# A change to a kernel

A Trainium2 kernel in raw Bass for eight cores. Each change is traced through the code before it is run; then its result is given, and at the end why.

## The inputs

From the reference program:

~~~python
kernel_name = 'mk_seq_postln_d1_jaxref_2048_8da6fa'
~~~

The reference program's inputs, by name, type and shape, before any split over the cores:

~~~text
L0_attn_x: float32 [8, 4096, 2048]
L0_attn_wq: float32 [2048, 2048]
L0_attn_wk: float32 [2048, 2048]
L0_attn_wv: float32 [2048, 2048]
L0_attn_wu: float32 [2048, 2048]
L0_attn_wo: float32 [2048, 2048]
L0_ffn_sim_matrix: float32 [2048, 16]
L0_ffn_gates: float32 [16]
L0_ffn_q_proj: float32 [16, 2048, 128]
L0_ffn_k_proj: float32 [16, 2048, 128]
L0_ffn_v_proj: float32 [16, 2048, 128]
L0_ffn_o_proj: float32 [16, 128, 2048]
~~~

## The kernel

This version passes the check below. Parts that the changes do not touch are left out, as marked.

~~~python
import contextlib
import math
import numpy as np
import ml_dtypes
import concourse.bass as bass
import concourse.mybir as mybir
from concourse.bass_utils import run_bass_kernel_spmd
F32 = mybir.dt.float32
BF16 = mybir.dt.bfloat16
AF = mybir.ActivationFunctionType
ALU = mybir.AluOpType
AX = mybir.AxisListType
L = 4096
D = 2048
NCH = 16
NH = 16
E = 16
NT = 32
ISC = 1.0 / math.sqrt(128.0)
NEG = -1.0e9
def fmap(ap):
    return ap.rearrange("(j p) n -> p j n", p=128)
def build_program():
    nc = bass.Bass("TRN2", target_bir_lowering=False,
                   dynamic_dma_scratch_size=16384)
    x_fm = nc.dram_tensor("x_fm", [D, L], F32, kind="ExternalInput").ap()
    wT = {k: nc.dram_tensor(k, [D, D], F32, kind="ExternalInput").ap()
          for k in ["wqT", "wkT", "wvT", "wuT", "woT"]}
    pallh = {k: nc.dram_tensor(k, [D, D], F32, kind="ExternalInput").ap()
             for k in ["pallq", "pallk", "pallv"]}
    oproj_h = nc.dram_tensor("oprojh", [128, E, D], F32,
                             kind="ExternalInput").ap()
    sim_h = nc.dram_tensor("sim", [D, E], F32, kind="ExternalInput").ap()
    gates_h = nc.dram_tensor("gates", [E, 1], F32, kind="ExternalInput").ap()
    z_fm = nc.dram_tensor("z_fm", [D, L], F32, kind="ExternalOutput").ap()
    xbf_s = nc.dram_tensor("xbf_s", [8, 128, NCH, 512], BF16,
                           kind="Internal").ap()
    oub_s = nc.dram_tensor("oub_s", [8, 128, NH, 512], BF16,
                           kind="Internal").ap()
    ybf_s = nc.dram_tensor("ybf_s", [8, 128, NCH, 512], BF16,
                           kind="Internal").ap()
    y32_s = nc.dram_tensor("y32_s", [D, L], F32, kind="Internal").ap()
    w3_s = nc.dram_tensor("w3_s", [80, L], BF16, kind="Internal").ap()
# ... lines 44 to 68 left out
    A = contextlib.ExitStack()
    with A:
        sem = lambda n: A.enter_context(nc.semaphore(n))
        A.enter_context(nc.sbuf_tensor("fence", [128, 106000], BF16))
        top = [16512]
        def at(name, shape, dt=F32, off=None):
            size = 4 if dt == F32 else 2
            for n in shape[1:]:
                size *= n
            size = (size + 31) // 32 * 32
            if off is None:
                off = top[0]
            top[0] = off + size
            return nc.alloc_sbuf_tensor_at(name, shape, dt, offset=off)
# ... lines 83 to 85 left out
        ones128 = at("ones128", [128, 128], BF16)
# ... lines 87 to 90 left out
        bm = at("bm", [128, 128])
# ... lines 92 to 103 left out
        top[0] = rt16_off + 1280
# ... lines 105 to 107 left out
        mid_off = ar0_off + 65536
# ... lines 109 to 156 left out
        ostg = [at("ostg_0", [128, D], off=ar0_off + 49152),
                at("ostg_1", [128, D], off=ar0_off + 57344),
                at("ostg_2", [128, D], off=hi_off + 16384)]
        top[0] = hi_off + 32768
        wstage = at("wstage", [128, 8, 128], BF16)
        accf1 = at("accf1", [128, 128])
        accf2 = at("accf2", [128, 128])
        assert top[0] <= top_off
        rstd = at("rstd", [128, 512], off=mid_off + 8192)
        aoN = at("aoN", [128, 512])
        invL = at("invL", [128, 512])
        a2 = at("a2", [128, 20, 512], off=ar1_off)
        waoT_0 = at("waoT_0", [128, E, 512], BF16)
        w3 = at("w3", [80, L], BF16)
        waoT_1 = at("waoT_1", [128, E, 512], BF16, off=hi_off)
        ys = at("ys", [128, 4, 512])
        asq = at("asq", [128, 2, 512], BF16)
        pt = at("pt", [128, 6, 512], BF16)
        m2 = at("m2", [128, 512], BF16)
        mx = at("mx", [128, 4, 8])
        negm = at("negm", [128, 4])
        sel3 = at("sel3", [80, E, 128], BF16)
        assert top[0] <= top_off
        with nc.psum_tensor("p0a", [1, 16], F32) as p0a, \
                nc.psum_tensor("p0b", [128, 16], F32) as p0b, \
                nc.psum_tensor("p0c", [128, 16], F32) as p0c:
            pass
        with nc.psum_tensor("pKV", [128, 1024], F32) as pKV, \
                nc.psum_tensor("pP", [128, 3, 1024], F32) as pP:
            pass
        with nc.psum_tensor("pN", [128, 2, 512], F32) as pN, \
                nc.psum_tensor("pQU", [128, 4, 512], F32) as pQU, \
                nc.psum_tensor("pO", [128, 2, 512], F32) as pO:
            pass
        with nc.psum_tensor("pX", [128, 4, 32], F32) as pX:
            pass
        with nc.psum_tensor("pBS", [128, 512], F32) as pBS:
            pass
        with nc.psum_tensor("pXw", [16, 512], F32) as pXw, \
                nc.psum_tensor("pR", [128, 512], F32) as pR, \
                nc.psum_tensor("pW", [128, 4, 512], F32) as pW, \
                nc.psum_tensor("pS1", [128, 512], F32) as pS1, \
                nc.psum_tensor("pS2", [128, 512], F32) as pS2:
            pass
        with nc.psum_tensor("pE0", [128, 1024], F32) as pE0, \
                nc.psum_tensor("pE1", [128, 1024], F32) as pE1, \
                nc.psum_tensor("pE2", [128, 1024], F32) as pE2, \
                nc.psum_tensor("pT3", [128, 512], BF16) as pT3:
            pass
        pPE = [pE1, pE2, pE0]
        with nc.psum_tensor("pAO", [128, 512], F32) as pAO, \
                nc.psum_tensor("pL", [128, 512], F32) as pL, \
                nc.psum_tensor("pO2", [128, 2, 512], F32) as pO2, \
                nc.psum_tensor("pSS", [128, 512], F32) as pSS, \
                nc.psum_tensor("pM", [128, 512], F32) as pM, \
                nc.psum_tensor("pS", [128, 2, 512], F32) as pS:
            pass
        def load_arena(e, arena, src, done):
            for g in range(4):
                e.dma_start(arena[:, 4 * g:4 * g + 4, :],
                            fmap(src)[:, 4 * g:4 * g + 4, :]
                            ).then_inc(done, 16)
# ... lines 219 to 222 left out
        def sp_setup(e):
            for dst, src in [
                    (selg[:], selg_h[:]), (bm[:], bm_h[:]),
                    (simn[:, :, 0:16],
                     sim_h.rearrange("(a p) b -> p a b", p=128)),
                    (sigG[:], gates_h.rearrange("e o -> o e")),
                    (o1x128[:], o1x128_h[:]), (constv[:], cv_h[:]),
                    (identb[:], identb_h[:]), (identf[:], identf_h[:]),
                    (causal[:], causal_h[:])]:
                e.dma_start(dst, src).then_inc(s_const, 16)
# ... lines 233 to 268 left out
        def ac_setup(e):
            e.wait_ge(s_const, 144)
            e.activation(sigG[:], sigG[:], AF.Exp,
                         scale=-1.0).then_inc(s_p0s, 1)
            e.wait_ge(s_p0p, 1)
            e.activation(simbc[0:1, :], p0a[:], AF.Sqrt).then_inc(s_p0s, 1)
        def pe_setup(e):
# ... lines 276 to 281 left out
            e.matmul(p0b[:], o1x128[:], simbc[0:1, :], start=True,
                     stop=True).then_inc(s_p0p, 1)
            e.matmul(p0c[:], o1x128[:], sigG[:], start=True,
                     stop=True).then_inc(s_p0p, 1)
            e.wait_ge(s_p0v, 8)
            for j in range(NCH):
# ... lines 288 to 291 left out
            e.matmul(p0b[:], o1x128[:], negcs[:], start=True,
                     stop=True).then_inc(s_p0p, 1)
            e.wait_ge(s_p0v, 12)
        s_kx = [sem(f"k0_and_x0_loaded{g}") for g in range(4)]
# ... lines 296 to 314 left out
        use_of = {ug: i for i, ug in enumerate(uses)}
        def load_half(e, dst, src, c0, g, done):
            e.dma_start(dst[:, 4 * g:4 * g + 4, :],
                        fmap(src)[:, 4 * g:4 * g + 4, c0:c0 + 1024]
                        ).then_inc(done, 16)
        def wait_x(e, q):
            if q == 0:
                return
            if q < 8:
                e.wait_ge(s_xa[q % 2], 64 * ((q + 1) // 2))
            else:
                e.wait_ge(s_xl[q % 2], 16 * ((q - 8) // 2 + 1))
        def wait_chunk_done(e, q):
            if q < 16:
                e.wait_ge(s_vp, 4 * q + 4)
            else:
                e.wait_ge(s_u, 8 * (q - 15))
        def po_kv(e):
            def load_x(q):
                if q >= 2:
                    wait_chunk_done(e, q - 2)
                    e.wait_ge(s_xst[q % 2], 16 * (q // 2))
                for g in range(4):
                    e.dma_start(xb[:, q % 2, 4 * g:4 * g + 4, :],
                                fmap(x_fm)[:, 4 * g:4 * g + 4,
                                           q * 512:(q + 1) * 512]
                                ).then_inc(s_xa[q % 2], 16)
# ... lines 342 to 375 left out
        def load_xb(e, q):
            t = q % 8
            wait_chunk_done(e, q - 2)
            if q < 10:
                e.wait_ge(s_xst[t % 2], 64)
            e.dma_start(xb[:, q % 2, :, :], xbf_s[t]
                        ).then_inc(s_xl[q % 2], 16)
        def sp_kv(e):
            for t in range(8):
                if t == 0:
                    for g in range(4):
                        e.wait_ge(s_kx[g], 32)
                else:
                    wait_x(e, t)
                e.dma_start(xbf_s[t], xb[:, t % 2, :, :]
                            ).then_inc(s_xst[t % 2], 16)
            for q in range(8, 17):
                load_xb(e, q)
        def pe_kv(e):
            def slot(kind, G):
                return pP[:, use_of[kind, G] % 3, :]
            def wait_slot(kind, G):
                u = use_of[kind, G]
                if u >= 3:
                    k0, G0 = uses[u - 3]
                    e.wait_ge(s_kev if k0 == "K" else s_vev, G0 + 1)
            def project(kind, G, j0, j1):
                w = (ar0a, ar0b, ar1a, ar1b)[2 * (G // 32) + (kind == "V")]
# ... lines 404 to 412 left out
                if j1 == NCH:
                    mm.then_inc(s_kp if kind == "K" else s_vp, 1)
            def kv(G):
                e.wait_ge(s_kev, G + 1)
# ... lines 417 to 450 left out
        def ac_kv(e):
            def cast_kv(p):
                e.wait_ge(s_kvmm, 32 * p + 32)
                e.activation(
                    KVb[:, 8 * p:8 * p + 8, :].rearrange("p a b -> p (a b)"),
                    pKV[:], AF.Copy).then_inc(s_kvb, 1)
            for G in range(64):
                if G == 33:
# ... lines 459 to 462 left out
                e.activation(ktm[:, G % 3, :], pP[:, use_of["K", G] % 3, :],
                             AF.Relu, scale=ISC).then_inc(s_kev, 1)
            cast_kv(1)
        def ve_kv(e):
            for G in range(64):
                e.wait_ge(s_vp, G + 1)
                if G >= 3:
                    e.wait_ge(s_kvmm, G - 2)
                e.tensor_copy(vtmr[:, G % 3, :],
                              pP[:, use_of["V", G] % 3, :]
                              ).then_inc(s_vev, 1)
# ... lines 474 to 483 left out
        def pe_qu(e):
            def o_product(hc, s):
                x = 8 * hc + s
                e.wait_ge(s_qev, x + 1)
                if x >= 2:
                    e.wait_ge(s_vb, x - 1)
                e.matmul(pO[:, s % 2, :], KVb[:, 8 * (hc // 8) + s, :],
                         qsb[:, s % 2, :], start=True,
                         stop=True).then_inc(s_o, 1)
            def norm(hc, s):
                x = 8 * hc + s
                e.wait_ge(s_osq, x + 1)
                if x >= 2:
                    e.wait_ge(s_iv, x - 1)
                else:
                    e.wait_ge(s_kvb, 2)
                e.matmul(pN[:, s % 2, :], ones128[:], osq[:, s % 2, :],
                         start=True, stop=True).then_inc(s_n, 1)
            for hc in range(16):
                wQ, wU = (ar0a, ar0b) if hc < 8 else (ar1a, ar1b)
# ... lines 504 to 509 left out
                for grp in range(16):
                    s = grp % 8
                    u = 16 * hc + grp
                    if u >= 4:
                        h0, g0 = (u - 4) // 16, (u - 4) % 16
                        e.wait_ge(s_qev if g0 < 8 else s_uev,
                                  8 * h0 + g0 % 8 + 1)
                    w = wQ if grp < 8 else wU
                    for j in range(NCH):
# ... lines 519 to 524 left out
                        elif j == 13 and 1 <= grp <= 8:
                            norm(hc, grp - 1)
                    mm.then_inc(s_q if grp < 8 else s_u, 1)
        def ac_qu(e):
            def relu(hc, s):
                x = 8 * hc + s
                e.wait_ge(s_q, x + 1)
                if x >= 2:
                    e.wait_ge(s_o, x - 1)
                e.activation(qsb[:, s % 2, :],
                             pQU[:, (16 * hc + s) % 4, :], AF.Relu,
                             scale=ISC).then_inc(s_qev, 1)
            def square(hc, s):
                x = 8 * hc + s
                e.wait_ge(s_o, x + 1)
                if x >= 2:
                    e.wait_ge(s_n, x - 1)
                e.activation(osq[:, s % 2, :], pO[:, s % 2, :],
                             AF.Square).then_inc(s_osq, 1)
            def inverse(hc, s):
                x = 8 * hc + s
                e.wait_ge(s_iv, x + 1)
                e.activation(inv[:, s % 2, :], inv[:, s % 2, :],
                             AF.Ln).then_inc(s_inv, 1)
                e.wait_ge(s_inv, 2 * x + 1)
                e.activation(inv[:, s % 2, :], inv[:, s % 2, :], AF.Exp,
                             scale=-0.5).then_inc(s_inv, 1)
            def silu(hc, s):
                x = 8 * hc + s
                e.wait_ge(s_u, x + 1)
                if x >= 2:
                    e.wait_ge(s_vo, x - 1)
                e.activation(uf[:, x % 2, :],
                             pQU[:, (16 * hc + 8 + s) % 4, :],
                             AF.Silu).then_inc(s_uev, 1)
# ... lines 560 to 570 left out
        def ve_qu(e):
            def clamp(hc, s):
                x = 8 * hc + s
                e.wait_ge(s_n, x + 1)
                e.tensor_scalar(inv[:, s % 2, :], pN[:, s % 2, :],
                                1.0 / 128.0, 1e-24, ALU.mult,
                                ALU.max).then_inc(s_iv, 1)
            def scale(hc, s):
                x = 8 * hc + s
                e.wait_ge(s_inv, 2 * x + 2)
                e.tensor_tensor(osb[:, s, :], pO[:, s % 2, :],
                                inv[:, s % 2, :],
                                ALU.mult).then_inc(s_vb, 1)
            def gate(hc, s):
                x = 8 * hc + s
                e.wait_ge(s_vb, x + 1)
                e.wait_ge(s_uev, x + 1)
                if x >= 4:
                    e.wait_ge(s_ost[x // 2 % 2], 16 * (x // 4))
                e.tensor_tensor(oust[:, x % 4, :], osb[:, s, :],
                                uf[:, x % 2, :], ALU.mult
                                ).then_inc(s_vo, 1)
# ... lines 593 to 599 left out
            def store(p):
                hc, s = p // 4, 2 * (p % 4)
                e.wait_ge(s_vo, 2 * p + 2)
                h = 8 * (hc // 8) + s
                e.dma_start(oub_s[hc % 8][:, h:h + 2, :],
                            oust[:, 2 * (p % 2):2 * (p % 2) + 2, :]
                            ).then_inc(s_ost[p % 2], 16)
# ... lines 607 to 641 left out
        NVU = 27
        WTE = 5
# ... lines 644 to 652 left out
        steps_before = [0]
# ... lines 654 to 657 left out
        def wait_y_stored(e, c):
            for g in range(4 * c, 4 * c + 4):
                e.wait_ge(s_ybs[g % 5], 32 * (g // 5 + 1))
# ... lines 661 to 691 left out
        def sp_first_ou(e):
            wait_chunk_done(e, 30)
            for i in range(2):
                e.wait_ge(s_ost[i], 16 * 18)
            e.dma_start(ou_0[:], oub_s[0]).then_inc(s_oul[0], 16)
        def sp_wo(e):
            def load_ou(c):
                if c == 1:
                    for i in range(2):
                        e.wait_ge(s_ost[i], 512)
                else:
                    e.wait_ge(s_wg, 16 * (c - 1))
                e.dma_start(ou[c % 2][:], oub_s[c]
                            ).then_inc(s_oul[c % 2], 16)
            def load_x(n):
                t, s = n // 16, n % 16
                if n >= 4:
                    e.wait_ge(s_av, n - 3)
                e.dma_start(
                    xs[:, n % 4, :],
                    x_fm[s * 128:(s + 1) * 128, t * 512:(t + 1) * 512]
                ).then_inc(s_xp[n % 4], 16)
            def store_y(m):
                c, p = m // 8, m % 8
                e.wait_ge(s_ln, 2 * m + 2)
                e.dma_start(
                    fmap(y32_s)[:, 2 * p:2 * p + 2,
                                c * 512:(c + 1) * 512],
                    abuf[:, (2 * m) % 20:(2 * m) % 20 + 2, :]
                ).then_inc(s_yst[m // 2 % 5], 16)
            def store_w(p):
                e.wait_ge(s_wte, 5 * p + 5)
                e.dma_start(w3_s[:, p * 512:(p + 1) * 512],
                            w3r[:]).then_inc(s_wts, 16)
# ... lines 726 to 742 left out
        def pe_wo(e):
# ... lines 744 to 765 left out
            def means(p):
                e.wait_ge(s_rc, p + 1)
                if p > 0:
                    e.wait_ge(s_mm1, 2 * p)
                e.matmul(pS1[:], bm[:], r128[:], start=True,
                         stop=True).then_inc(s_bm, 1)
                e.wait_ge(s_s2, p + 1)
                if p > 0:
                    e.wait_ge(s_wte, WTE * p)
                e.matmul(pBS[:], bm[:], s2c[:], start=True,
                         stop=True).then_inc(s_bs, 1)
            def ltrans(p):
                e.wait_ge(s_var, p + 1)
                for u in range(4):
                    us = slice(u * 128, (u + 1) * 128)
                    e.matmul(pX[:, u, 0:16], r128[:, us], selg[:],
                             start=True, stop=True)
                for u in range(4):
                    us = slice(u * 128, (u + 1) * 128)
                    mm = e.matmul(pX[:, u, 16:17], vb1[0:1, us],
                                  onesf[0:1, :], start=True, stop=True)
                mm.then_inc(s_tt, 1)
            def wtrans(p):
                e.wait_ge(s_vu, NVU * p + 27)
                for u in range(4):
                    mm = e.transpose(pXw[:, u * 128:(u + 1) * 128],
                                     wrt[:, 4 * p + u, :], identf[:])
                mm.then_inc(s_wtp, 1)
# ... lines 794 to 823 left out
        def ac_wo(e):
            def square(n):
                e.wait_ge(s_av, n + 1)
                if n >= 5:
                    e.wait_ge(s_st, (n - 5) // 4 + 1)
                e.activation(asq1[:, n % 5, :], abuf[:, n % 20, :],
                             AF.Square).then_inc(s_sq, 1)
            def square_sums(p):
                e.wait_ge(s_st, 4 * p + 4)
                if p > 0:
                    e.wait_ge(s_bs, p)
                e.activation(s2c[:], pS2[:], AF.Copy).then_inc(s_s2, 1)
            def mean(p):
                e.wait_ge(s_bm, p + 1)
                if p > 0:
                    e.wait_ge(s_ln, 16 * p)
                    e.wait_ge(s_var, p)
                e.activation(mu1[:], pS1[:], AF.Copy).then_inc(s_mm1, 1)
                e.activation(musq1[:], pS1[:],
                             AF.Square).then_inc(s_mm1, 1)
            def rsqrt(p):
                e.wait_ge(s_var, p + 1)
                e.activation(rs1[:], vb1[:], AF.Ln,
                             bias=constv[:, 0:1]).then_inc(s_rt, 1)
                e.wait_ge(s_rt, 2 * p + 1)
                e.activation(rs1[:], rs1[:], AF.Exp,
                             scale=-0.5).then_inc(s_rt, 1)
            def tokens(p):
                e.wait_ge(s_vu, NVU * p + 2)
                e.activation(rtk[:, 2, :], rtk[:, 0, :], AF.Ln,
                             bias=constv[:, 0:1]).then_inc(s_tk, 1)
                e.activation(rtk[:, 3, :], rtk[:, 1, :], AF.Ln,
                             scale=float(D)).then_inc(s_tk, 1)
                e.wait_ge(s_tk, 4 * p + 2)
                e.activation(rtk[:, 2, :], rtk[:, 2, :], AF.Exp,
                             scale=-0.5).then_inc(s_tk, 1)
                e.activation(rtk[:, 3, :], rtk[:, 3, :], AF.Exp,
                             scale=0.5).then_inc(s_tk, 1)
            def rexp(p):
                e.wait_ge(s_vu, NVU * p + 23)
                e.activation(rt16[:, 0, :], rt16[:, 3, :],
                             AF.Exp).then_inc(s_ex, 1)
# ... lines 866 to 888 left out
        def ve_wo(e):
            def add_res(n):
                e.wait_ge(s_wg, n + 1)
                e.wait_ge(s_xp[n % 4], 16 * (n // 4 + 1))
                if n >= 20:
                    g = n // 4
                    e.wait_ge(s_yst[g % 5], 32 * (g // 5))
                    e.wait_ge(s_ybs[g % 5], 32 * (g // 5))
                e.tensor_tensor(abuf[:, n % 20, :], pW[:, n % 4, :],
                                xs[:, n % 4, :], ALU.add).then_inc(s_av, 1)
            def variance(p):
                e.wait_ge(s_lg, 4 * p + 4)
                if p > 0:
                    e.wait_ge(s_tt, p)
                    e.wait_ge(s_rt, 2 * p)
                e.tensor_copy(r128[:], pR[:]).then_inc(s_rc, 1)
                e.wait_ge(s_mm1, 2 * p + 2)
                e.wait_ge(s_bs, p + 1)
                e.tensor_tensor(vb1[:], pBS[:], musq1[:],
                                ALU.subtract).then_inc(s_var, 1)
# ... lines 909 to 926 left out
            def tokens(p):
                e.wait_ge(s_tt, p + 1)
                v0 = pX[:, :, 16:17].rearrange("p a o -> p (a o)")
                e.tensor_copy(rtk[:, 0, :], v0).then_inc(s_vu, 1)
                e.tensor_single_scalar(rtk[:, 1, :], v0, 1e-36,
                                       ALU.max).then_inc(s_vu, 1)
# ... lines 933 to 994 left out
            def route2(p):
                n = NVU * p + 7
                e.wait_ge(s_ex, p + 1)
                e.reduce_sum(col(0), d3(0), axis=AX.X).then_inc(s_vu, 1)
                e.wait_ge(s_vu, n + 17)
                e.reciprocal(rtc[:, 0:4], rtc[:, 0:4]).then_inc(s_vu, 1)
                e.tensor_tensor(d3(2), d3(0), d3(1),
                                ALU.mult).then_inc(s_vu, 1)
                e.wait_ge(s_vu, n + 19)
                e.tensor_tensor(wrt[:, 4 * p:4 * p + 4, :], d3(2), bcc(0),
                                ALU.mult).then_inc(s_vu, 1)
# ... lines 1006 to 1060 left out
        s_mixs = sem("mix_step")
# ... lines 1062 to 1065 left out
        def wpart(pi, hf, j, nn):
            if pi == 0:
                return (ar1b, ar1a)[hf][:, j, nn * 512:(nn + 1) * 512]
            c0 = hf * 1024 + nn * 512
            return (arena0 if pi == 1 else arena1)[:, j, c0:c0 + 512]
        def po_mix(e):
            load_arena(e, arena0, pallh["pallk"], s_pk)
            e.wait_ge(s_pe, first_of[1])
            load_arena(e, arena1, pallh["pallv"], s_pv)
        def ac_mix(e):
            e.wait_ge(s_pe, first_of[2])
            e.wait_ge(s_t3, 8)
            for h in range(E):
                if h >= 3:
                    e.wait_ge(s_oc, stage_user[h] + 1)
                e.dma_start(ostg[stage_of[h]][:], oproj_h[:, h, :]
                            ).then_inc(s_op[stage_of[h]], 16)
        def sp_mix(e):
            for i in range(3, len(seq)):
                load_y(e, i)
        def steps_of_tile(pi, g):
            x = max(x for x, it in enumerate(items)
                    if it[1] == pi and it[2] == g)
            return steps_before[x + 1]
        def mix_item(e, x, between=None):
# ... lines 1091 to 1102 left out
            if x in trans_at:
                k = trans_at[x]
                src = qtm if k < 8 else ktm2
                e.wait_ge(s_mixs,
                          steps_of_tile(k // 8, 4 * (k % 8) + 3))
                if k > 0:
# ... lines 1109 to 1115 left out
            if x >= 3:
                e.wait_ge(s_mixs, steps_before[x - 3] + 1)
            for j in range(NCH):
                if j == 4 and between:
# ... lines 1120 to 1128 left out
        def pe_mix(e):
            for x in range(2, len(items)):
                mix_item(e, x)
        def mix(e, x):
# ... lines 1133 to 1144 left out
            if x > 0:
                e.wait_ge(s_mixs, n)
            e.tensor_tensor(
                wstage[:, :, :],
# ... lines 1149 to 1151 left out
                .broadcast_to([128, 8, 128]),
                ALU.mult).then_inc(s_mixs, 1)
            e.wait_ge(s_mixs, n + 1)
            e.reduce_sum(
                acc.rearrange("p (b o) -> p b o", o=1),
                wstage[:, :, :].rearrange("p a b -> p b a"),
                axis=AX.X).then_inc(s_mixs, 1)
            if hf:
                e.wait_ge(s_mixs, n + 2)
                e.tensor_tensor(accf2[:], accf2[:], part,
                                ALU.add).then_inc(s_mixs, 1)
                e.wait_ge(s_mixs, n + 3)
                e.tensor_copy(dst[:, g, :], accf2[:]).then_inc(s_mixs, 1)
            if pi == 2 and hf and g >= 16:
                h = g - 16
# ... lines 1167 to 1180 left out
        def ve_mix(e):
            for x in range(4, len(items)):
                mix(e, x)
        s_m2z = sem("shift_rows_zeroed")
        s_w3 = sem("w_rows_loaded")
        s_wb = sem("w_broadcast")
        s_yl = [sem(f"y_block_loaded{i}") for i in range(4)]
        s_s1 = sem("scores_for_max")
        s_mx = sem("block_max")
        s_nm = sem("negmax_ready")
        s_mt = sem("negmax_rows")
        s_hi = sem("shift_row_step")
        s_sT = sem("scores_t")
        s_exp = sem("probs_t")
        s_pva = sem("pv_accumulated")
        s_il = sem("inverse_sum_step")
        s_an = sem("ao_normalized")
        s_wa = sem("wao_pair_scaled")
        s_o2 = sem("out_block")
        s_vq = sem("out_block_added")
        s_sq2 = sem("out_block_squared")
        s_ss = sem("out_sumsq")
        s_rs = sem("out_rstd_step")
        s_vz = sem("ln2_step")
        s_zst = [sem(f"z_stored{i}") for i in range(10)]
        SLOTS = 16
        def waoT(c):
            return waoT_1 if c % 2 else waoT_0
        def c0(T):
            return 2 * T * (T + 1)
        def p1_slot(T, b):
            return b * 5 // (4 * (T + 1))
        def p2_slot(T, kb):
            return 6 + kb * 5 // (4 * (T + 1))
        def q_off(T, kb):
            return max(0, kb - 4 * T) * 128
        def spread(n):
            return [(j + 1) * 16 // (n + 1) for j in range(n)]
        WP = [2, 3, 4, 4, 3]
        wp0 = [0, 2, 5, 9, 13]
        norm_at = [2, 4, 6, 7, 8, 9, 10, 11]
        def sp_out(e):
            def load_y(n):
                if n >= 128:
                    return
                t, s = n // 16, n % 16
                if n >= 4:
                    e.wait_ge(s_vq, n - 3)
                e.dma_start(
                    ys[:, n % 4, :],
                    y32_s[s * 128:(s + 1) * 128, t * 512:(t + 1) * 512]
                ).then_inc(s_yl[n % 4], 16)
            e.wait_ge(s_wts, 128)
            e.wait_ge(s_pe, len(items))
            e.wait_ge(s_mixs, steps_before[-1])
            e.wait_ge(s_oc, 16)
            e.dma_start(w3[:], w3_s).then_inc(s_w3, 16)
# ... lines 1238 to 1245 left out
        def po_out(e):
            for c in range(8):
                for p in range(8):
                    m = 8 * c + p
                    e.wait_ge(s_vz, m + 1)
                    e.dma_start(
                        fmap(z_fm)[:, 2 * p:2 * p + 2,
                                   c * 512:(c + 1) * 512],
                        a2[:, (2 * m) % 20:(2 * m) % 20 + 2, :]
                    ).then_inc(s_zst[m % 10], 16)
            for i in range(10):
                e.wait_ge(s_zst[i], 16 * ((64 - i + 9) // 10))
        def pe_out(e):
            def wait_bank(T, k):
                prev, n1 = k - 2, 4 * (T + 1)
                if prev < 0:
                    if T > 0:
                        e.wait_ge(s_wa, 16 * T + prev + 1)
                elif prev < n1:
                    e.wait_ge(s_mx, c0(T) + prev + 1)
                else:
                    e.wait_ge(s_exp, c0(T) + prev - n1 + 1)
            def max_block(T, b):
                u, kb = b // (T + 1), b % (T + 1)
                i = 4 * T + u
                N = 512 if kb < T else (u + 1) * 128
# ... lines 1272 to 1274 left out
                mm = e.matmul(pS[:, b % 2, 0:N],
                              qfm[:, i * 128:(i + 1) * 128],
                              kfm[:, kb * 512:kb * 512 + N],
                              start=True, stop=(kb < T))
                if kb == T:
                    mm = e.matmul(pS[:, b % 2, N - 128:N], identb[:],
                                  causal[:], start=False, stop=True)
                mm.then_inc(s_s1, 1)
            def shift_rows(T):
                e.wait_ge(s_nm, T + 1)
                for u in range(4):
                    mm = e.matmul(pM[0:1, u * 128:(u + 1) * 128],
                                  negm[:, u:u + 1], identf[:],
                                  start=True, stop=True)
                mm.then_inc(s_mt, 1)
            def st_block(T, kb):
                n1 = 4 * (T + 1)
                q0 = q_off(T, kb)
                wait_bank(T, n1 + kb)
                if kb == 0:
                    e.wait_ge(s_hi, 2 * T + 2)
                dst = pS[:, (n1 + kb) % 2, :]
                e.matmul(dst[:, q0:512], kfm[:, kb * 128:(kb + 1) * 128],
                         qfm[:, T * 512 + q0:(T + 1) * 512],
                         start=True, stop=False)
                mm = e.matmul(dst[:, q0:512], ones128[:], m2[:, q0:512],
                              start=False, stop=(kb < 4 * T))
                if kb >= 4 * T:
                    mm = e.matmul(dst[:, q0:q0 + 128], causal[:],
                                  identb[:], start=False, stop=True)
                mm.then_inc(s_sT, 1)
            def pv_block(T, kb):
                idx = c0(T) + kb
                q0 = q_off(T, kb)
                last = kb == 4 * T + 3
                e.wait_ge(s_exp, idx + 1)
                if kb == 0 and T > 0:
                    e.wait_ge(s_an, T)
                elif kb == 0:
                    e.wait_ge(s_mixs, steps_before[-1])
                e.matmul(pL[:, q0:512], ones128[:], pt[:, idx % 6, q0:512],
                         start=(kb == 0), stop=last)
                e.matmul(pAO[:, q0:512], vtm[:, kb, :],
                         pt[:, idx % 6, q0:512], start=(kb == 0),
                         stop=last).then_inc(s_pva, 1)
            def w_bcast(T, ei):
                if ei < 2:
                    e.wait_ge(s_exp, c0(T + 1) + ei - 1)
                else:
                    e.wait_ge(s_wa, 16 * T + ei - 1)
                if T == 0 and ei == 0:
                    e.wait_ge(s_w3, 32)
                e.matmul(pS[:, ei % 2, :], sel3[:, ei, :],
                         w3[:, T * 512:(T + 1) * 512], start=True,
                         stop=True).then_inc(s_wb, 1)
            def p2_item(T, kb):
                if kb < 4 * T + 4:
                    st_block(T, kb)
                if kb >= 2:
                    pv_block(T, kb - 2)
            def sumsq(n):
                e.wait_ge(s_sq2, n + 1)
                if n % 16 == 0 and n > 0:
                    e.wait_ge(s_rs, 2 * (n // 16) - 1)
                e.matmul(pSS[:], ones128[:], asq[:, n % 2, :],
                         start=(n % 16 == 0),
                         stop=(n % 16 == 15)).then_inc(s_ss, 1)
            for T in range(9):
                n1 = 4 * (T + 1)
                for k in range(SLOTS):
                    b_items = [b for b in range(n1)
                               if T < 8 and p1_slot(T, b) == k]
                    k_items = [kb for kb in range(n1)
                               if T < 8 and p2_slot(T, kb) == k]
                    if T < 8 and k == 10:
                        k_items += [n1, n1 + 1]
                    w_items = []
                    if T < 8 and k >= 11:
                        w_items = [wp0[k - 11] + p for p in range(WP[k - 11])]
                    at_b, at_k = spread(len(b_items)), spread(len(k_items))
                    at_w = spread(len(w_items))
                    if T > 0:
                        c = T - 1
                        n = 16 * c + k
                        if n >= 2:
# ... lines 1360 to 1362 left out
                    for ei in range(E):
                        if T > 0:
                            if k == 0:
                                e.wait_ge(s_wa, 16 * c + ei + 1)
                            mm = e.matmul(
                                pO2[:, n % 2, :],
                                arena0[:, ei, k * 128:(k + 1) * 128],
                                waoT(c)[:, ei, :],
                                start=(ei == 0), stop=(ei == E - 1))
                            if ei == E - 1:
                                mm.then_inc(s_o2, 1)
                        if T < 8 and k == 5 and ei == 7:
                            shift_rows(T)
                        for b, pos in zip(b_items, at_b):
                            if pos == ei:
                                max_block(T, b)
                        for kb, pos in zip(k_items, at_k):
                            if pos == ei:
                                p2_item(T, kb)
                        for wi, pos in zip(w_items, at_w):
                            if pos == ei:
                                w_bcast(T, wi)
                    if T > 0 and n > 0:
                        sumsq(n - 1)
            sumsq(127)
        def ve_out(e):
            def block_max(T, b):
                idx = c0(T) + b
                u, kb = b // (T + 1), b % (T + 1)
                N = 512 if kb < T else (u + 1) * 128
                e.wait_ge(s_s1, idx + 1)
                e.reduce_max(mx[:, u, kb:kb + 1], pS[:, b % 2, 0:N],
                             axis=AX.X).then_inc(s_mx, 1)
            def neg_max(T):
                e.wait_ge(s_mx, c0(T + 1))
                if T > 0:
                    e.wait_ge(s_mt, T)
                e.reduce_max(negm[:].rearrange("p (a o) -> p a o", o=1),
                             mx[:, :, 0:T + 1], axis=AX.X,
                             negate=True).then_inc(s_nm, 1)
            def shift_rows(T):
                e.wait_ge(s_mt, T + 1)
                if T == 0:
                    e.wait_ge(s_m2z, 1)
                e.tensor_copy(m2[0:1, :], pM[0:1, :]).then_inc(s_hi, 1)
                e.wait_ge(s_hi, 2 * T + 1)
                e.tensor_tensor(m2[32:33, :], pM[0:1, :], m2[0:1, :],
                                ALU.subtract).then_inc(s_hi, 1)
            def ao_norm(T):
                e.wait_ge(s_il, 2 * T + 2)
                e.tensor_tensor(aoN[:], pAO[:], invL[:],
                                ALU.mult).then_inc(s_an, 1)
                e.wait_ge(s_an, T + 1)
            def scale(T, ei):
                x = 16 * T + ei
                e.wait_ge(s_wb, x + 1)
                e.tensor_tensor(waoT(T)[:, ei, :], aoN[:],
                                pS[:, ei % 2, :],
                                ALU.mult).then_inc(s_wa, 1)
            def add_res(n):
                e.wait_ge(s_o2, n + 1)
                e.wait_ge(s_yl[n % 4], 16 * (n // 4 + 1))
                if n >= 20:
                    m = n // 2
                    e.wait_ge(s_zst[m % 10], 16 * (m // 10))
                e.tensor_tensor(a2[:, n % 20, :], pO2[:, n % 2, :],
                                ys[:, n % 4, :], ALU.add).then_inc(s_vq, 1)
            def norm(c, p):
                m = 8 * c + p
                ab = a2[:, (2 * m) % 20:(2 * m) % 20 + 2, :]
                if p == 0:
                    e.wait_ge(s_rs, 2 * c + 2)
                e.tensor_tensor(
                    ab, ab, rstd[:].rearrange("p (o n) -> p o n", o=1)
                    .broadcast_to([128, 2, 512]),
                    ALU.mult).then_inc(s_vz, 1)
            e.memset(m2[:], 0.0).then_inc(s_m2z, 1)
            for T in range(10):
                n1 = 4 * (T + 1)
                for k in range(SLOTS):
                    n = 16 * (T - 1) + k
                    if 1 <= n <= 128 and T > 0:
                        add_res(n - 1)
                    b_items = [b for b in range(n1)
                               if T < 8 and p1_slot(T, b) == k]
                    for b in b_items[:len(b_items) // 2]:
                        block_max(T, b)
# ... lines 1450 to 1453 left out
                    if T < 8:
# ... lines 1455 to 1458 left out
                        elif k >= 11:
                            if k == 11:
                                ao_norm(T)
                            for p in range(WP[k - 11]):
                                scale(T, wp0[k - 11] + p)
        def ac_out(e):
            def probs(T, kb):
                idx, n1 = c0(T) + kb, 4 * (T + 1)
                q0 = q_off(T, kb)
                e.wait_ge(s_sT, idx + 1)
                if idx >= 6:
                    e.wait_ge(s_pva, idx - 5)
                e.activation(pt[:, idx % 6, q0:512],
                             pS[:, (n1 + kb) % 2, q0:512], AF.Exp,
                             scale=ISC).then_inc(s_exp, 1)
            def inv_sum(T):
                e.wait_ge(s_pva, c0(T + 1))
                if T > 0:
                    e.wait_ge(s_an, T)
                e.activation(invL[:], pL[:], AF.Ln).then_inc(s_il, 1)
                e.wait_ge(s_il, 2 * T + 1)
                e.activation(invL[:], invL[:], AF.Exp,
                             scale=-1.0).then_inc(s_il, 1)
            def square(n):
                e.wait_ge(s_vq, n + 1)
                if n >= 2:
                    e.wait_ge(s_ss, n - 1)
                e.activation(asq[:, n % 2, :], a2[:, n % 20, :],
                             AF.Square).then_inc(s_sq2, 1)
            def rsqrt(c):
                e.wait_ge(s_ss, 16 * c + 16)
                if c > 0:
                    e.wait_ge(s_vz, 8 * c)
                e.activation(rstd[:], pSS[:], AF.Ln, scale=1.0 / D,
                             bias=constv[:, 0:1]).then_inc(s_rs, 1)
                e.wait_ge(s_rs, 2 * c + 1)
                e.activation(rstd[:], rstd[:], AF.Exp,
                             scale=-0.5).then_inc(s_rs, 1)
            for T in range(10):
                n1 = 4 * (T + 1)
                for k in range(SLOTS):
                    n = 16 * (T - 1) + k
                    if 1 <= n <= 128 and T > 0:
                        square(n - 1)
                    if T >= 2 and k == 1:
                        rsqrt(T - 2)
                    for kb in range(n1):
                        if T < 8 and p2_slot(T, kb) == k:
                            probs(T, kb)
                    if T < 8 and k == 11:
                        inv_sum(T)
        block = A.enter_context(nc.Block())
        @block.tensor
        def _(e):
            pe_setup(e)
            pe_kv(e)
            pe_qu(e)
            pe_wo(e)
            pe_mix(e)
            pe_out(e)
        @block.vector
        def _(e):
            ve_setup(e)
            ve_kv(e)
            ve_qu(e)
            ve_wo(e)
            ve_mix(e)
            ve_out(e)
        @block.scalar
        def _(e):
            ac_setup(e)
            ac_kv(e)
            ac_qu(e)
            ac_wo(e)
            ac_mix(e)
            ac_out(e)
        @block.gpsimd
        def _(e):
            po_kv(e)
            po_wo(e)
            po_mix(e)
            po_out(e)
        @block.sync
        def _(e):
            sp_setup(e)
            sp_kv(e)
            sp_qu(e)
            sp_wo(e)
            sp_mix(e)
            sp_out(e)
    return nc
_NC_CACHE = {}
def _get_program():
    if "prog" not in _NC_CACHE:
        _NC_CACHE["prog"] = build_program()
    return _NC_CACHE["prog"]
# ... lines 1555 to 1579 left out
~~~

## The check

Each version is built for the chip and then run in the instruction-level simulator with its race detector on. The run must end, and the outputs must be finite and agree with the reference within bounds. A version can fail by a data race, a semaphore race, a deadlock, NaN or inf, wrong values, a read of memory that it has not written, or a refusal by the build. The simulator fills memory that was never written with NaN and refuses most reads of bytes that still belong to an earlier tile.

## Change 1, to the kernel above

~~~diff
--- before.py
+++ after.py
@@ -165,12 +165,14 @@
         rstd = at("rstd", [128, 512], off=mid_off + 8192)
         aoN = at("aoN", [128, 512])
         invL = at("invL", [128, 512])
+        sums = at("sums", [128, 512])
+        assert top[0] <= mid_off + 16384
         a2 = at("a2", [128, 20, 512], off=ar1_off)
         waoT_0 = at("waoT_0", [128, E, 512], BF16)
         w3 = at("w3", [80, L], BF16)
         waoT_1 = at("waoT_1", [128, E, 512], BF16, off=hi_off)
         ys = at("ys", [128, 4, 512])
-        asq = at("asq", [128, 2, 512], BF16)
+        asq = at("asq", [128, 4, 512], BF16)
         pt = at("pt", [128, 6, 512], BF16)
         m2 = at("m2", [128, 512], BF16)
         mx = at("mx", [128, 4, 8])
@@ -1192,14 +1194,19 @@
         s_hi = sem("shift_row_step")
         s_sT = sem("scores_t")
         s_exp = sem("probs_t")
-        s_pva = sem("pv_accumulated")
+        s_lz = sem("sum_bank_zeroed")
+        s_lg4 = sem("probs_of_four_blocks_summed")
+        s_lc = sem("prob_sums_copied")
+        s_bl = sem("prob_sums_on_all_rows")
         s_il = sem("inverse_sum_step")
         s_an = sem("ao_normalized")
         s_wa = sem("wao_pair_scaled")
         s_o2 = sem("out_block")
         s_vq = sem("out_block_added")
         s_sq2 = sem("out_block_squared")
-        s_ss = sem("out_sumsq")
+        s_ss = sem("squares_of_four_out_blocks")
+        s_ssc = sem("out_square_sums_copied")
+        s_bq = sem("out_variance_on_all_rows")
         s_rs = sem("out_rstd_step")
         s_vz = sem("ln2_step")
         s_zst = [sem(f"z_stored{i}") for i in range(10)]
@@ -1282,6 +1289,8 @@
                 mm.then_inc(s_s1, 1)
             def shift_rows(T):
                 e.wait_ge(s_nm, T + 1)
+                if T > 1:
+                    e.wait_ge(s_rs, 2 * (T - 2) + 1)
                 for u in range(4):
                     mm = e.matmul(pM[0:1, u * 128:(u + 1) * 128],
                                   negm[:, u:u + 1], identf[:],
@@ -1312,11 +1321,30 @@
                     e.wait_ge(s_an, T)
                 elif kb == 0:
                     e.wait_ge(s_mixs, steps_before[-1])
-                e.matmul(pL[:, q0:512], ones128[:], pt[:, idx % 6, q0:512],
-                         start=(kb == 0), stop=last)
                 e.matmul(pAO[:, q0:512], vtm[:, kb, :],
                          pt[:, idx % 6, q0:512], start=(kb == 0),
-                         stop=last).then_inc(s_pva, 1)
+                         stop=last)
+                if kb % 4 == 3:
+                    if kb == 3:
+                        if T == 0:
+                            e.wait_ge(s_lz, 1)
+                        else:
+                            e.wait_ge(s_lc, T)
+                    for g in range(4):
+                        qg, r = q_off(T, kb - 3 + g), 32 * g if T else 0
+                        mm = e.matmul(
+                            pL[r:r + 32, qg:512], ones128[:, 0:32],
+                            pt[:, (idx - 3 + g) % 6, qg:512],
+                            start=(kb == 3 and (T > 0 or g == 0)),
+                            stop=last, skip_group_check=True)
+                    mm.then_inc(s_lg4, 1)
+            def sum_rows(T):
+                e.wait_ge(s_lc, T + 1)
+                e.wait_ge(s_hi, 2 * T + 2)
+                if T > 1:
+                    e.wait_ge(s_rs, 2 * (T - 1) - 1)
+                e.matmul(pM[:], bm[:], sums[:], start=True,
+                         stop=True).then_inc(s_bl, 1)
             def w_bcast(T, ei):
                 if ei < 2:
                     e.wait_ge(s_exp, c0(T + 1) + ei - 1)
@@ -1330,15 +1358,27 @@
             def p2_item(T, kb):
                 if kb < 4 * T + 4:
                     st_block(T, kb)
-                if kb >= 2:
+                if 2 <= kb < 4 * T + 6:
                     pv_block(T, kb - 2)
+                if kb == 4 * T + 6:
+                    sum_rows(T)
             def sumsq(n):
-                e.wait_ge(s_sq2, n + 1)
-                if n % 16 == 0 and n > 0:
-                    e.wait_ge(s_rs, 2 * (n // 16) - 1)
-                e.matmul(pSS[:], ones128[:], asq[:, n % 2, :],
-                         start=(n % 16 == 0),
-                         stop=(n % 16 == 15)).then_inc(s_ss, 1)
+                s = n % 16
+                if s % 4 == 3:
+                    e.wait_ge(s_sq2, n + 1)
+                    if s == 3 and n > 3:
+                        e.wait_ge(s_ssc, n // 16)
+                    for g in range(4):
+                        mm = e.matmul(
+                            pSS[32 * g:32 * g + 32, :], ones128[:, 0:32],
+                            asq[:, g, :], start=(s == 3), stop=(s == 15),
+                            skip_group_check=True)
+                    mm.then_inc(s_ss, 1)
+            def variance(c):
+                e.wait_ge(s_ssc, c + 1)
+                e.wait_ge(s_il, 2 * min(c + 2, 8) - 1)
+                e.matmul(pM[:], bm[:], sums[:], start=True,
+                         stop=True).then_inc(s_bq, 1)
             for T in range(9):
                 n1 = 4 * (T + 1)
                 for k in range(SLOTS):
@@ -1347,7 +1387,7 @@
                     k_items = [kb for kb in range(n1)
                                if T < 8 and p2_slot(T, kb) == k]
                     if T < 8 and k == 10:
-                        k_items += [n1, n1 + 1]
+                        k_items += [n1, n1 + 1, n1 + 2]
                     w_items = []
                     if T < 8 and k >= 11:
                         w_items = [wp0[k - 11] + p for p in range(WP[k - 11])]
@@ -1371,6 +1411,8 @@
                                 start=(ei == 0), stop=(ei == E - 1))
                             if ei == E - 1:
                                 mm.then_inc(s_o2, 1)
+                            if T > 1 and k == 1 and ei == 12:
+                                variance(c - 1)
                         if T < 8 and k == 5 and ei == 7:
                             shift_rows(T)
                         for b, pos in zip(b_items, at_b):
@@ -1385,6 +1427,7 @@
                     if T > 0 and n > 0:
                         sumsq(n - 1)
             sumsq(127)
+            variance(7)
         def ve_out(e):
             def block_max(T, b):
                 idx = c0(T) + b
@@ -1437,6 +1480,8 @@
                     .broadcast_to([128, 2, 512]),
                     ALU.mult).then_inc(s_vz, 1)
             e.memset(m2[:], 0.0).then_inc(s_m2z, 1)
+            e.wait_ge(s_mixs, steps_before[-1])
+            e.memset(pL[:], 0.0).then_inc(s_lz, 1)
             for T in range(10):
                 n1 = 4 * (T + 1)
                 for k in range(SLOTS):
@@ -1467,29 +1512,41 @@
                 q0 = q_off(T, kb)
                 e.wait_ge(s_sT, idx + 1)
                 if idx >= 6:
-                    e.wait_ge(s_pva, idx - 5)
+                    e.wait_ge(s_lg4, (idx - 6) // 4 + 1)
                 e.activation(pt[:, idx % 6, q0:512],
                              pS[:, (n1 + kb) % 2, q0:512], AF.Exp,
                              scale=ISC).then_inc(s_exp, 1)
             def inv_sum(T):
-                e.wait_ge(s_pva, c0(T + 1))
+                e.wait_ge(s_lg4, c0(T + 1) // 4)
+                if T > 1:
+                    e.wait_ge(s_bq, T - 1)
+                e.activation(sums[:], pL[:], AF.Copy).then_inc(s_lc, 1)
+                e.wait_ge(s_bl, T + 1)
                 if T > 0:
                     e.wait_ge(s_an, T)
-                e.activation(invL[:], pL[:], AF.Ln).then_inc(s_il, 1)
+                e.activation(invL[:], pM[:], AF.Ln,
+                             scale=float(D)).then_inc(s_il, 1)
                 e.wait_ge(s_il, 2 * T + 1)
                 e.activation(invL[:], invL[:], AF.Exp,
                              scale=-1.0).then_inc(s_il, 1)
             def square(n):
                 e.wait_ge(s_vq, n + 1)
-                if n >= 2:
-                    e.wait_ge(s_ss, n - 1)
-                e.activation(asq[:, n % 2, :], a2[:, n % 20, :],
+                if n >= 4:
+                    e.wait_ge(s_ss, n // 4)
+                e.activation(asq[:, n % 4, :], a2[:, n % 20, :],
                              AF.Square).then_inc(s_sq2, 1)
+            def square_sums(c):
+                e.wait_ge(s_ss, 4 * c + 4)
+                if c < 7:
+                    e.wait_ge(s_bl, c + 2)
+                else:
+                    e.wait_ge(s_bq, 7)
+                e.activation(sums[:], pSS[:], AF.Copy).then_inc(s_ssc, 1)
             def rsqrt(c):
-                e.wait_ge(s_ss, 16 * c + 16)
+                e.wait_ge(s_bq, c + 1)
                 if c > 0:
                     e.wait_ge(s_vz, 8 * c)
-                e.activation(rstd[:], pSS[:], AF.Ln, scale=1.0 / D,
+                e.activation(rstd[:], pM[:], AF.Ln,
                              bias=constv[:, 0:1]).then_inc(s_rs, 1)
                 e.wait_ge(s_rs, 2 * c + 1)
                 e.activation(rstd[:], rstd[:], AF.Exp,
@@ -1498,9 +1555,11 @@
                 n1 = 4 * (T + 1)
                 for k in range(SLOTS):
                     n = 16 * (T - 1) + k
+                    if T >= 2 and k == 1:
+                        square_sums(T - 2)
                     if 1 <= n <= 128 and T > 0:
                         square(n - 1)
-                    if T >= 2 and k == 1:
+                    if T >= 2 and k == (2 if T < 9 else 1):
                         rsqrt(T - 2)
                     for kb in range(n1):
                         if T < 8 and p2_slot(T, kb) == k:
~~~

### Trace

1. The diff in order.
- SBUF: `sums` [128,512] F32 follows `invL`, with an assert at mid_off + 16384. `asq` goes from 2 to 4 slots, so `pt`, `m2`, `mx`, `negm` and `sel3` move up 2048 bytes.
- Semaphores: `s_pva` goes; `s_lz`, `s_lg4`, `s_lc`, `s_bl`, `s_ssc` and `s_bq` come; `s_ss` now counts groups of four.
- PE: `shift_rows` gains a wait on `s_rs`. `pv_block` sums probabilities four blocks at a time into quadrants of pL. `sum_rows` and `variance` multiply `bm` by `sums` into pM. `sumsq` works on every fourth block. Slot 10 gets item n1+2. `variance(c - 1)` sits at k=1, ei=12, and `variance(7)` at the end.
- VE: a wait on `s_mixs` and a memset of pL.
- ACT: `probs`, `inv_sum`, `square` and `rsqrt` are rewaited; `square_sums` is new; `rsqrt` moves to k=2 for T<9.

2. Space. `rstd`, `aoN`, `invL` and `sums` are 2048 bytes each from mid_off + 8192, so they end at mid_off + 16384 exactly; the new assert holds. From hi_off the tail is 16384 + 8192 + 4096 + 6144 + 1024 + 128 + 32 + 4096 = 40096 bytes. `top_off` lies in an omitted line, so that assert cannot be formed here.

3. What does `m2` now overlap? It begins at hi_off + 34816, where `accf1` and `accf2` (512 bytes each) were; before, it lay on `wstage` at hi_off + 32768. `e.memset(m2[:], 0.0)` precedes the new wait on `s_mixs`, while mixing ends with `e.tensor_copy(dst[:, g, :], accf2[:])`. That is a write after a read on one VE queue with no printed wait between. Lines 1167 to 1180 may come in between and are left out. This remains a possible race, not a certain one: ScalarE and VectorE queues are strict FIFO in the Trainium skill's PSUM page, though that page does not settle how a detector treats the pair.

4. pL at T=0. Every r is 0, so rows 0 to 31 accumulate four blocks; g=0 has start=True over 512 columns. The other rows hold the memset zeros. PE waits `s_lz` 1 before the first pL matmul, and VE waits for all mix steps before the memset. At T=1, kb=3 the four matmuls write rows 0, 32, 64 and 96, each with start=True and qg=0. By the Trainium skill's PSUM page the start clears only the quadrants written, so the groups do not erase each other. The final group adds narrower columns. `e.wait_ge(s_lc, T)` keeps PE from overwriting before ACT's copy. Clean.

5. `pt` reuse. `probs` at idx=6 waits `s_lg4` ≥ 1, covering indices 0 to 3; idx=10 waits 2, covering 4 to 7. c0(T) = 0, 4, 12, 24 are multiples of four, so groups never straddle T. The PV matmuls precede the group's last matmul on PE, and matmuls complete in program order. At T=2, idx=12 to 23, idx=22 waits 5: indices 16 to 19, enough for slot 16 % 6 = 4.

6. `asq` and pSS. square(4) waits `s_ss` 1, which sumsq(3) gives at the end of PE slot n=4; square(5) at slot 6 needs the same value. sumsq(19) waits `s_ssc` 1 before restarting pSS. square_sums(0) runs at T=2, k=1 and needs `s_ss` 4, which comes from sumsq(15) at the end of T=2, k=0. That closes.

7. pM and `sums`. At T=2, variance(0) waits `s_ssc` 1 and `s_il` 3, so the Ln of inv_sum(1) has read pM. shift_rows(2) waits `s_rs` 1, the Ln of rsqrt(0). sum_rows(2) waits `s_hi` 6, after VE's reads. inv_sum(2) waits `s_bq` 1 before overwriting `sums`; square_sums(0) waits `s_bl` 2. At the end, variance(7) waits `s_ssc` 8 and `s_il` 15. All are ordered. `scale=float(D)` undoes a 1/D in `bm`, which fits its use for means; the contents of `bm` are not printed.

8. Where in a slot is `sum_rows` issued, and can ACT reach the copy it waits for? For T=1, n1=8. Since 6 + 7*5//8 = 10, only kb=7 has slot 10, so k_items = [7, 8, 9, 10]. `spread(4)` gives 16//5=3, 6, 9 and 12. Item kb=10 = 4T+6 calls `sum_rows(1)` at ei=12.
PE there executes `e.wait_ge(s_lc, T + 1)`, that is `s_lc` ≥ 2. Only `inv_sum` increments `s_lc`, and the second increment is inv_sum(1), on ACT at T=1, k=11.

9. ACT's program at T=1, k=11. n = 11, and `if 1 <= n <= 128 and T > 0: square(n - 1)` comes before `inv_sum(T)`. square(10) waits `s_vq` ≥ 11. That eleventh increment is VE's add_res(10), which waits `e.wait_ge(s_o2, n + 1)`, `s_o2` ≥ 11.
On PE, block n=10 belongs to T=1, k=10, and its increment is attached only at `if ei == E - 1`, ei=15. PE is held at ei=12 of that very slot.
The cycle is PE sum_rows(1) → ACT inv_sum(1) → ACT square(10) → VE add_res(10) → PE block 10 at ei=15 → PE sum_rows(1).

10. Can anything break it? An engine waits in its own program order, so ACT cannot take inv_sum ahead of square(10). A position of 15 would place the item after the increment, but L items give at most L*16//(L+1); T=7 has n1=32, kb=26 to 31 in slot 10, so L=9 and the last position is 14. T=0 escapes because square is not called there. Hidden lines 1360 to 1362 precede the ei loop and cannot supply block 10's increment. The previous code had no PE wait on ACT's inverse sum in this slot, so this dependency is new.

11. Forecast: T=0 completes, then at T=1 PE, ACT and VE wait on each other for ever. This holds on every schedule. The `m2` over `accf2` overlap would come earlier in time but is only a possible race within one in-order queue, so deadlock ranks first.

Verdict before the run: it deadlocks (chance of passing: 3 in 100).

### Result

The version deadlocked.

~~~text
DeadlockException: Deadlock detected!
simulate(): machine quiescent with 5 timeline(s) still parked — deadlock:
  Core 0: DVE waits for PE, PE waits for ACT, ACT waits for DVE.
  Core 0: DVE is stuck at I-27644 (EventSemaphore, just before kernel.py:1471): out_block (Sem214) is 10 and must be >= 11. PE I-19831 (Matmult, kernel.py:1407) would add 1, but comes 5 instructions after I-19826, where PE is stuck; 117 more instructions would add to it.
  Core 0: PE is stuck at I-19826 (EventSemaphore, just before kernel.py:1346): prob_sums_copied (Sem209) is 1 and must be >= 2. ACT I-31235 (Activation, kernel.py:1523) would add 1, but comes 4 instructions after I-31231, where ACT is stuck; 6 more instructions would add to it.
  Core 0: ACT is stuck at I-31231 (EventSemaphore, just before kernel.py:1536): out_block_added (Sem215) is 10 and must be >= 11. DVE I-27646 (TensorTensor, kernel.py:1471) would add 1, but comes 2 instructions after I-27644, where DVE is stuck; 117 more instructions would add to it.
  Core 0: PL is stuck at I-32341 (EventSemaphore, just before kernel.py:1258): ln2_step (Sem221) is 0 and must be >= 1. DVE I-27716 (TensorTensor, kernel.py:1478) would add 1, but comes 72 instructions after I-27644, where DVE is stuck; 63 more instructions would add to it.
  Core 0: SP is stuck at I-33261 (EventSemaphore, just before kernel.py:1236): out_block_added (Sem215) is 10 and must be >= 11. DVE I-27646 (TensorTensor, kernel.py:1471) would add 1, but comes 2 instructions after I-27644, where DVE is stuck; 117 more instructions would add to it.
~~~

## Trying a fix

Steps 8 and 9 found this cycle: PE waits at `s_lc` 2 (it is 1), ACT at `s_vq` 11 and DVE at `s_o2` 11 (both 10). A repair must issue `sum_rows(T)` after block 10's increment; slot 11 does so and leaves ACT's order alone.

~~~diff
--- before.py
+++ after.py
@@ -1388,5 +1388,7 @@
                                if T < 8 and p2_slot(T, kb) == k]
                     if T < 8 and k == 10:
-                        k_items += [n1, n1 + 1, n1 + 2]
+                        k_items += [n1, n1 + 1]
+                    if T < 8 and k == 11:
+                        k_items += [n1 + 2]
                     w_items = []
                     if T < 8 and k >= 11:
~~~

Block 10's `s_o2` increment now precedes `sum_rows(T)`, so `square(10)` and then the copy in `inv_sum` can run. In slot 11 `sum_rows` sits at ei=8, and neither broadcast there, at ei=5 and 10, waits for the inverse sum. `variance` keeps its place, because the `square` in ACT's slot 1 needs only the block of slot 0, whose `s_o2` increment PE issues before `variance`. What remains is what the deadlock hid: later races and the unprinted contents of `bm`. None looks likely to fail. Chance of passing: 85 in 100.

The patched version passed the check.

The pass confirms that no deadlock remains and that the hunk, the only one tried, suffices. It cures the fault by placement: no wait is added or dropped. It gives up `sum_rows` in slot 10, next to the last PV blocks, and keeps the grouped sums. By the printed order, running `inv_sum(T)` ahead of `square(n - 1)` on ACT would also open the cycle, so the try's "must" is too strict; that order was not run; neither was the patched version on a chip.

## Why change 1 failed

The deciding rule is in the code: each engine meets its waits in program order, so no wait may depend on an increment behind it on its own queue. Before the change PE had no wait on ACT's inverse sum in this slot, so ACT's `square` ahead of it could wait for the block in progress. A chip would hang too: the Trainium skill's page on debugging hangs lists unsatisfiable semaphore waits among the causes.

The trace in hindsight. Steps 8 to 10 decided it: recounted, the positions 3, 6, 9 and 12 and the latest position 14 at T=7 (nine items) hold, and the message prints the same three waits.

Step 3's suspicion, `m2` over `accf1` and `accf2`, stands unchanged in the patched version, so the check does not object to it; that says nothing about a chip. That step and step 2's unformed `top_off` assert rested on left-out lines, as did step 7's reading of `bm`. The pass is consistent with steps 4 to 7, whose lines the repair leaves in force.

To carry over. When a matmul that waits on ScalarE is added inside a slot, follow ScalarE's queue up to the awaited increment and check that nothing ahead of it needs, directly or through another engine, a result that the tensor queue issues behind the new wait.
